# A change to a kernel

A Trainium2 kernel in raw Bass. Each change is traced through the code before it is run; then its result is given, and at the end why.

## The inputs

The reference program's inputs, by name, type and shape:

~~~text
L0_attn_x: float32 [4, 256, 256]
L0_attn_Wq: float32 [256, 256]
L0_attn_Wkv_down: float32 [64, 256]
L0_attn_Wk_up: float32 [256, 64]
L0_attn_Wv_up: float32 [256, 64]
L0_attn_Wo: float32 [256, 256]
L0_ffn_w_fc: float32 [1024, 256]
L0_ffn_w_proj: float32 [256, 1024]
~~~

## The kernel

This version passes the check below. Parts that the changes do not touch are left out, as marked.

~~~python
import concourse.bass as bass
from concourse import mybir
from contextlib import ExitStack
B, T, C, L, H, F = 4, 256, 256, 64, 16, 1024
HD = C // H
P = 128
WINDOW, SINK = 64, 4
TT_ = T // P
CC = C // P
FC = F // P
G = 4
NT = H // G
BLK = 64
VW = HD + 1
QB = 128.0
LN_EPS, FFN_EPS = 1e-5, 1e-6
BIAS_ROWS = BLK + 2 * H + SINK
# ... lines 18 to 21 left out
def layer_kernel(nc, x, wq, wkv, wku, wvu, wo, wfc, wproj, c_idf, c_idh, c_idb, c_mask0, c_mask1,
# ... lines 23 to 29 left out
    with ctx:
        def sb(name, shape, dt):
            return ctx.enter_context(nc.sbuf_tensor(name, shape, dt))
        def sem(name):
            return ctx.enter_context(nc.semaphore(name))
# ... lines 35 to 40 left out
        bias = sb("bias", [BIAS_ROWS, 2 * H + 1, P], bf16)
# ... lines 42 to 54 left out
        wqT = sb("wqT", [P, 2, CC, H, 2, HD], fp16)
        wkvT = sb("wkvT", [P, 2, CC, L], fp16)
        wkT = sb("wkT", [L, 2, H, 2, HD], fp16)
# ... lines 58 to 75 left out
        un = sb("un", [P, 2], fp32)
        xin = sb("xin", [P, TT_, C], fp32)
        st1 = sb("st1", [P, TT_, 6], fp32)
        mv1 = sb("mv1", [P, TT_, 2], fp32)
        ve1 = sb("ve1", [P, TT_], fp32)
        rs1 = sb("rs1", [P, TT_], fp32)
        xn = sb("xn", [P, TT_, C], fp32)
        st2 = sb("st2", [P, TT_, 6], fp32)
        mv2 = sb("mv2", [P, TT_, 2], fp32)
# ... lines 85 to 91 stand in the diff
        txs = sb("txs", [P, TT_, C], fp32)
        xhT = sb("xhT", [P, CC, T], fp16)
        xlT = sb("xlT", [P, CC, T], fp16)
        thT = sb("thT", [P, CC, T], fp16)
        tlT = sb("tlT", [P, CC, T], fp16)
        latH = sb("latH", [L, T], fp16)
        latL = sb("latL", [L, T], fp16)
        latSH = sb("latSH", [L, H, SINK], fp16)
        latSL = sb("latSL", [L, H, SINK], fp16)
# ... lines 101 to 108 left out
        vs32 = sb("vs32", [H * SINK, H, HD], fp32)
        VSH = sb("VSH", [H * SINK, H, VW], fp16)
        VSL = sb("VSL", [H * SINK, H, VW], fp16)
# ... lines 112 to 114 left out
        mhl = sb("mhl", [P, TT_, 2, H], bf16)
        E32 = sb("E32", [P, 4, 2, 2 * T], fp32)
        EH = sb("EH", [P, G, NT, T], fp16)
        EL = sb("EL", [P, G, NT, T], fp16)
        ES32 = sb("ES32", [H * SINK, T], fp32)
        ESH = sb("ESH", [H * SINK, T], fp16)
        ESL = sb("ESL", [H * SINK, T], fp16)
        rden = sb("rden", [P, TT_, H], fp32)
        y = sb("y", [P, TT_, C], fp32)
# ... lines 124 to 130 stand in the diff
        mvh = sb("mvh", [P, TT_, 2], fp32)
        veh = sb("veh", [P, TT_], fp32)
        rsh = sb("rsh", [P, TT_], fp32)
        ch = sb("ch", [P, TT_, F], fp32)
        t2s = sb("t2s", [P, TT_, F], fp32)
        gh = sb("gh", [P, TT_], fp32)
        ghr = sb("ghr", [P, TT_], fp32)
        ga2 = sb("ga2", [P, TT_], fp32)
        a2 = sb("a2", [P, TT_], fp32)
        t2h = sb("t2h", [P, TT_, FC, P], fp16)
        t2l = sb("t2l", [P, TT_, FC, P], fp16)
        ring = [ctx.enter_context(nc.psum_tensor(f"ring{i}", [P, 2, 512], fp32)) for i in range(3)]
        aux = ctx.enter_context(nc.psum_tensor("aux", [P, 512], fp32))
        acc = ctx.enter_context(nc.psum_tensor("acc", [P, 512], fp32))
        ps_wq, ps_wku, ps_wvu = ring[0][:, 0, :], ring[0][0:L, 1, 0:C], ring[0][0:L, 1, C:2 * C]
        ps_wkv, ps_wo = ring[1][:, 0, 0:CC * L], ring[1][:, 1, :]
        def stage(name, per):
            return sem(name), per, 0
        primed = []
        def primed_stage(name, per):
            primed.append(sem(name))
            return primed[-1], per, 1
        ld_id = sem("ld_id"); ld_const = sem("ld_const"); ld_w = [sem(f"ld_w{n}") for n in ("q", "kv", "ku", "vu", "o")]; ld_wf = sem("ld_wf"); ld_wp = sem("ld_wp")
        ld_x = stage("ld_x", 16); ld_res = stage("ld_res", 16); st_out = primed_stage("st_out", 16)
        memsets = sem("memsets")
        N_SET = 8
        N_CONST = 16 * 11
        passed = sem("passed")
        w_tr = sem("w_tr"); w_ev = sem("w_ev"); w_sq = sem("w_sq"); w_lo = sem("w_lo"); w_thr = sem("w_thr"); w_neg = sem("w_neg"); w_sqtot = sem("w_sqtot"); bounds = sem("bounds"); roots = sem("roots"); scales = sem("scales"); undo = sem("undo"); w_abs = sem("w_abs"); w_tot = sem("w_tot"); w_tern = sem("w_tern")
        dve_pro = sem("dve_pro"); means = sem("means")
        pool_pro = sem("pool_pro")
        tr_x = stage("tr_x", 1); mm_lat = stage("mm_lat", 1); mm_q = stage("mm_q", 1)
        mm_k = stage("mm_k", 1); mm_v = stage("mm_v", 1);
        xh_ok = stage("xh_ok", 1); xl_ok = stage("xl_ok", 1); th_ok = stage("th_ok", 1); tl_ok = stage("tl_ok", 1)
        lath_ok = stage("lath_ok", 2); latl_ok = stage("latl_ok", 2); qh_ok = stage("qh_ok", 1); q_ok = stage("q_ok", 1)
# ... lines 166 to 172 stand in the diff
        s2 = stage("s2", 4); s2s = primed_stage("s2s", 1); ex = primed_stage("ex", 4); exh = stage("exh", 4); el_ok = primed_stage("el_ok", 4); exs = stage("exs", 2); els = stage("els", 1)
        pv = primed_stage("pv", TT_); y_ok = stage("y_ok", TT_); tr_y = primed_stage("tr_y", 1)
        yh_ok = stage("yh_ok", 1); yl_ok = stage("yl_ok", 1); mm_wo = primed_stage("mm_wo", 1)
# ... lines 176 to 183 stand in the diff
            v = b * per + (per if k is None else k) + start
            if not isinstance(v, int) or v > start:
                eng.wait_ge(s, v)
        def wait_before(eng, st, b):
            wait(eng, st, b, 0)
        def wait_apart(eng, st, b, k=None):
            wait(eng, st, b, k)
            if not isinstance(b, int):
                eng.sem_inc(passed, 1)
        x_v = x.rearrange("b (i p) c -> b p i c", p=P)
        out_v = out.rearrange("b (i p) c -> b p i c", p=P)
        USES = (
# ... lines 196 to 199 left out
            + [("t2T", i, [(t2l_ok, i + 1)]) for i in range(TT_)]
            + [("f_v", 0, [(v_ok, 1), (vs_ok, 1)])]
# ... lines 202 to 205 left out
        AT = {(n, i): u for u, (n, i, _) in enumerate(USES)}
        def take(eng, name, i, b, back, front):
            u = AT[(name, i)]
            v, cur = u, True
            while True:
# ... lines 211 to 217 left out
                if cur and not (front if is_front else back):
# ... lines 219 to 231 left out
            return ring[u % 3]
# ... lines 233 to 241 left out
        def _(sp):
# ... lines 243 to 248 left out
            for dst, src in ((rowlo, c_rowlo), (gmask, c_gmask), (vsmask, c_vsmask), (idh, c_idh), (VSH, c_vsones),
                             (idb, c_idb), (mask0, c_mask0), (mask1, c_mask1), (msink, c_msink), (mov, c_mov),
                             (bias, c_bias)):
                view = dst[:].bitcast(mybir.dt.uint16) if dst.dtype == bf16 else dst[:]
                sp.dma_start(view, src).then_inc(ld_const, 16)
            def body(b, back, front, rows):
                if back:
                    wait_before(sp, xa_ok, b)
                    sp.dma_start(xres[:], x_v[b]).then_inc(ld_res[0], 16)
                    wait(sp, o_ok, b)
                    sp.dma_start(out_v[b], ob[:]).then_inc(st_out[0], 16)
            schedule(sp, body)
            wait(sp, st_out, B - 1)
        @block.gpsimd
        def _(pool):
            for n, (dst, v) in enumerate(((neghalf, -0.5), (wsq, 0.0), (ones, 1.0), (BDH, 0.0), (BDL, 0.0),
                                          (VH, 1.0), (VL, 0.0), (VSL, 0.0))):
# ... lines 266 to 269 left out
            def norms():
                pool.wait_ge(bounds, 1)
                nc.gpsimd.tensor_tensor(rsq[:], sq[:], neghalf[:], ALU.pow).then_inc(pool_pro, 1)
                pool.wait_ge(pool_pro, 1)
                nc.gpsimd.tensor_tensor(root[:], sq[:], rsq[:], ALU.mult).then_inc(roots, 1)
            def low_half(b, r):
                gp, tp = divmod(r, 2)
                wait(pool, ex, b, r + 1)
                wait(pool, exh, b, r + 1)
                if r == 0:
                    wait_before(pool, pv, b)
                at = (slice(None), slice(2 * gp, 2 * gp + 2), slice(2 * tp, 2 * tp + 2))
# ... lines 282 to 287 stand in the diff
                if rows:
                    wait_apart(pool, var1, n)
                    nc.gpsimd.tensor_scalar(ve1[:], mv1[:, :, 1], LN_EPS, None, ALU.add).then_inc(pool_f[0], 1)
                    wait(pool, pool_f, n, 1)
                    nc.gpsimd.tensor_tensor(rs1[:], ve1[:], neghalf[:, 0:TT_], ALU.pow).then_inc(rstd1[0], 1)
                if back:
                    for r in range(1, 4):
                        low_half(b, r)
                    wait(pool, exs, b)
                    nc.gpsimd.tensor_tensor(ESL[:], ES32[:], ESH[:], ALU.subtract).then_inc(els[0], 1)
                if front:
# ... lines 299 to 303 left out
                    nc.gpsimd.tensor_scalar(a1[:], ga1[:], gam128[:, 0:1], None, ALU.mult).then_inc(a1_ok[0], 1)
                    if not back:
                        pool.wait_ge(w_thr, 2)
                        nc.gpsimd.tensor_scalar(neg_t[:, 1], wpr_r[:].rearrange("p a k -> p (a k)"), nthr[:, 1:2], None, ALU.is_lt).then_inc(w_neg, 1)
                if back:
                    for i in range(TT_):
                        wait_apart(pool, gh_ok, b, i + 1)
                        nc.gpsimd.tensor_scalar(veh[:, i:i + 1], mvh[:, i, 1:2], FFN_EPS, None, ALU.add).then_inc(pool_b[0], 1)
                        wait(pool, pool_b, b, 3 * i + 1)
                        nc.gpsimd.tensor_tensor(rsh[:, i:i + 1], veh[:, i:i + 1], neghalf[:, 0:1], ALU.pow).then_inc(pool_b[0], 1)
# ... lines 314 to 320 stand in the diff
                    if not (back or front):
                        norms()
                    wait_apart(pool, gx_ok, n)
                    nc.gpsimd.tensor_scalar(ve2[:], mv2[:, :, 1], FFN_EPS, None, ALU.add).then_inc(pool_f[0], 1)
                    wait(pool, pool_f, n, 2)
                    nc.gpsimd.tensor_tensor(rs2[:], ve2[:], neghalf[:, 0:TT_], ALU.pow).then_inc(pool_f[0], 1)
                    wait(pool, pool_f, n, 3)
# ... lines 328 to 333 stand in the diff
            act.dma_start(wq_r[:], wq.rearrange("(c p) k -> p c k", p=P)).then_inc(ld_w[0], 16)
            act.dma_start(wkv_r[:], wkv).then_inc(ld_w[1], 16)
            act.dma_start(wvu_r[:], wvu.rearrange("(c p) k -> p c k", p=P)).then_inc(ld_w[3], 16)
            for n, w in enumerate((wq_r, wkv_r, wku_r, wvu_r, wo_r)):
                act.wait_ge(ld_w[n], 16)
                if n == 0:
                    act.wait_ge(memsets, N_SET)
                rows = w.shape[0]
                flat = w[:].rearrange("p a k -> p (a k)") if len(w.shape) == 3 else w[:]
                nc.scalar.activation(junk[0:rows, n, 0:flat.shape[1]], flat, ACT.Square, accum_out=wsq[0:rows, n, 0:1]).then_inc(w_sq, 1)
# ... lines 344 to 347 left out
            nc.scalar.activation(wkvT[:, 0], ps_wkv.rearrange("p (c l) -> p c l", c=CC), ACT.Copy, scale=sc[:, 1:2]).then_inc(w_ev, 1)
            for c in range(CC):
                nc.scalar.activation(wqT[:, 0, c, :, :, :], ps_wq[:, c * C:(c + 1) * C].rearrange("p (h e) -> p h e", h=H).unsqueeze(2).to_broadcast([P, H, 2, HD]),
                                     ACT.Copy, scale=sc[:, 0:1]).then_inc(w_ev, 1)
            act.wait_ge(w_tr, 3)
            nc.scalar.activation(woT[:, 0], ps_wo.rearrange("p (c k) -> p c k", c=CC), ACT.Copy, scale=sc[:, 4:5]).then_inc(w_ev, 1)
            def up_weights():
                nc.scalar.activation(wkT[:, 0], ps_wku.rearrange("p (h e) -> p h e", h=H).unsqueeze(2).to_broadcast([L, H, 2, HD]),
                                     ACT.Copy, scale=sc[0:L, 2:3]).then_inc(w_ev, 1)
                nc.scalar.activation(wvT[:, 0], ps_wvu, ACT.Copy, scale=sc[0:L, 3:4]).then_inc(w_ev, 1)
            def body(b, back, front, rows):
                f = b + 1
                def exponentials(r):
                    gp, tp = divmod(r, 2)
                    at = (slice(None), slice(2 * gp, 2 * gp + 2), slice(2 * tp, 2 * tp + 2))
                    src = ring[AT[("p2", r)] % 3]
# ... lines 364 to 366 left out
                    nc.scalar.activation(E32[:, r], src[:], ACT.Exp, scale=un[:, 0:1]).then_inc(ex[0], 1)
                    nc.scalar.activation(EH[at].rearrange("p g t q -> p g (t q)"), src[:], ACT.Exp, scale=un[:, 0:1]).then_inc(exh[0], 1)
                if back and rows:
                    wait(act, xn_ok, b + 1)
                    act.dma_start(xin[:], x_v[b + 2]).then_inc(ld_x[0], 16)
                if back:
                    for i in range(TT_):
                        wait(act, fc, b, i + 1)
                        if i == 0:
                            wait(act, a1_ok, b)
                            wait_before(act, t2, b)
                        nc.scalar.activation(gl[:, i, :], ring[AT[("fc", i)] % 3][:].rearrange("p a n -> p (a n)"),
                                             ACT.Gelu, scale=a1[:, i:i + 1]).then_inc(gelu[0], 1)
                if front:
                    wait(act, tr_x, f)
                    src = ring[AT[("f_tr", 0)] % 3]
                    if back:
                        wait(act, mm_q, b)
                    nc.scalar.activation(xhT[:], src[:, 0, :].rearrange("p (c t) -> p c t", c=CC), ACT.Copy).then_inc(xh_ok[0], 1)
                    if back:
                        wait(act, fc, b)
                    nc.scalar.activation(thT[:], src[:, 1, :].rearrange("p (c t) -> p c t", c=CC), ACT.Copy).then_inc(th_ok[0], 1)
                    if not back:
                        up_weights()
                if back:
                    wait(act, s2s, b)
                    wait_before(act, pv, b)
                    for e in (ES32, ESH):
                        nc.scalar.activation(e[:], aux[0:H * SINK, 0:T], ACT.Exp, scale=un[0:H * SINK, 0:1]).then_inc(exs[0], 1)
                    exponentials(0)
                    exponentials(1)
                if front:
# ... lines 399 to 401 left out
                    nc.scalar.activation(latH[:], aux[0:L, 0:T], ACT.Copy).then_inc(lath_ok[0], 1)
                    nc.scalar.activation(latSH[:], aux[0:L, 0:SINK].unsqueeze(1).to_broadcast([L, H, SINK]),
                                         ACT.Copy).then_inc(lath_ok[0], 1)
# ... lines 405 to 407 left out
                    exponentials(2)
                    exponentials(3)
                if front:
                    wait(act, mm_q, f)
                    if back:
                        wait(act, q_ok, b)
                    nc.scalar.activation(qh[:], ring[AT[("f_q", 0)] % 3][:].rearrange("p a n -> p (a n)"), ACT.Copy).then_inc(qh_ok[0], 1)
                    wait(act, mm_k, f)
                    if back:
# ... lines 417 to 429 stand in the diff
                        wait(act, pv, b)
                    else:
                        act.wait_ge(memsets, N_SET)
                    slot = ring[AT[("f_v", 0)] % 3]
                    nc.scalar.activation(VH[:, :, :, 0:HD], slot[:].rearrange("p a n -> p (a n)")[:, 0:3 * C]
                                         .rearrange("p (j h d) -> p j h d", j=3, h=H), ACT.Copy, scale=KV_SCALE).then_inc(vh_ok[0], 1)
                    if not back:
                        weights_transposed()
                if back:
# ... lines 439 to 444 stand in the diff
                    nc.scalar.activation(tern[:, 0, c * C:(c + 1) * C], wfc_r[:, c, :], ACT.Abs,
                                         accum_out=wsum[:, 0, c:c + 1]).then_inc(w_abs, 1)
            def weights_transposed():
                for c, src in enumerate((acc[:], aux[:])):
                    act.wait_ge(w_tr, 4 + c)
                    nc.scalar.activation(fcT[:, c, :], src.bitcast(fp16), ACT.Copy).then_inc(w_ev, 1)
                for j in range(2):
                    act.wait_ge(w_tr, 6 + j)
                    nc.scalar.activation(prT[:, 4 * j:4 * j + 4, :], ring[j][:, 0, :].bitcast(fp16).rearrange("p (k c) -> p k c", k=4),
                                         ACT.Copy).then_inc(w_ev, 1)
            schedule(act, body)
        @block.vector
        def _(dve):
# ... lines 458 to 465 left out
            def squared_norms():
                dve.wait_ge(w_sqtot, 1)
                nc.vector.tensor_scalar(sq[:], acc[:, 0:10].rearrange("p (a c) -> p a c", a=5)[:, :, 0], LEAST, None, ALU.max).then_inc(bounds, 1)
            def scale_factors():
                dve.wait_ge(roots, 1)
                nc.vector.tensor_scalar(sc[:], rsq[:], NORM, None, ALU.mult).then_inc(scales, 1)
                did_pro(nc.vector.tensor_scalar(rr[:, 0:1], root[:, 0:1], root[:, 2:3], 1.0 / (NORM ** 2 * HD ** 0.5), ALU.mult, ALU.mult))
                did_pro(nc.vector.tensor_scalar(rr[:, 1:2], root[:, 4:5], root[:, 3:4], NORM ** -2, ALU.mult, ALU.mult))
                settle_pro()
                nc.vector.tensor_scalar(un[:], rr[:], root[:, 1:2], 1.0 / (NORM * KV_SCALE), ALU.mult, ALU.mult).then_inc(undo, 1)
            def weight_low_halves(up):
                def low(ev, k, lo, src, hi):
                    dve.wait_ge(w_ev, ev)
                    nc.vector.scalar_tensor_tensor(out=lo, in0=src, scalar=sc[0:src.shape[0], k:k + 1], in1=hi,
                                                   op0=ALU.mult, op1=ALU.subtract).then_inc(w_lo, 1)
# ... lines 481 to 490 left out
            def weights():
                dve.wait_ge(w_tot, 1)
                did_pro(nc.vector.tensor_reduce(out=gam[:], in_=acc[:, 0:2 * FC].rearrange("p (a c) -> p a c", a=2), axis=AX.X, op=ALU.add))
                settle_pro()
                nc.vector.tensor_scalar(gam128[:], gam[:], 1.0 / (F * C * QB), None, ALU.mult).then_inc(means, 1)
                did_pro(nc.vector.tensor_scalar(thr[:], gam[:], 1.0 / (F * C), FFN_EPS, ALU.mult, ALU.add))
                settle_pro()
                nc.vector.tensor_scalar(nthr[:], thr[:], -0.5, None, ALU.mult).then_inc(w_thr, 1)
                nc.vector.tensor_scalar(thr[:], thr[:], 0.5, None, ALU.mult).then_inc(w_thr, 1)
            def weight_sums():
                dve.wait_ge(ld_wp, 16)
                nc.vector.tensor_reduce(out=wsum[:, 1, :], in_=flat(wpr_r).rearrange("p (a k) -> p a k", k=C), axis=AX.X, op=ALU.add,
                                        apply_absolute_value=True).then_inc(w_abs, 1)
            def ternary(n):
# ... lines 505 to 511 left out
                nc.vector.scalar_tensor_tensor(out=tern[:, n], in0=w, scalar=thr[:, n:n + 1], in1=neg_t[:, n],
                                               op0=ALU.is_gt, op1=ALU.subtract).then_inc(w_tern, 1)
            def body(b, back, front, rows):
                f = b + 1
                steps = {"f": 0, "b": 0}
                def did(ins, w):
                    steps[w] += 1
                    ins.then_inc((dve_f if w == "f" else dve_b)[0], 1)
                def settle(w, how=wait):
                    how(dve, dve_f if w == "f" else dve_b, b + 2 if w == "f" else b, steps[w])
                def maxima(r):
                    wait(dve, s1, f, r + 1)
                    src = ring[AT[("f_p1", r)] % 3]
# ... lines 525 to 533 left out
                def row_stats():
                    wait(dve, ld_x, n)
                    for i in range(TT_):
                        did(nc.vector.bn_stats(st1[:, i, :], xin[:, i, :]), "f")
                    settle("f", wait_apart)
                    for i in range(TT_):
                        nc.vector.bn_aggr(mv1[:, i, :], st1[:, i, :]).then_inc(var1[0], 1)
                def row_norm():
                    wait(dve, rstd1, n)
                    wait(dve, var1, n)
                    if front:
                        wait(dve, tr_x, b + 1)
                    for i in range(TT_):
                        nc.vector.tensor_scalar(xn[:, i, :], xin[:, i, :], mv1[:, i, 0:1], rs1[:, i:i + 1],
                                                ALU.subtract, ALU.mult).then_inc(xn_ok[0], 1)
                    wait(dve, xn_ok, n)
                    for i in range(TT_):
                        did(nc.vector.bn_stats(st2[:, i, :], xn[:, i, :]), "f")
                    settle("f", wait_apart)
# ... lines 553 to 562 stand in the diff
                        nc.vector.tensor_reduce(out=gx[:, i:i + 1], in_=cx[:, i, :], axis=AX.X, op=ALU.max,
                                                apply_absolute_value=True).then_inc(gx_ok[0], 1)
# ... lines 565 to 572 stand in the diff
                    nc.vector.tensor_copy(mov[BLK:BLK + 2 * H, :], aux[BLK:BLK + 2 * H, 0:T // 2].bitcast(bf16)).then_inc(mT_ok[0], 1)
                if not (back or front):
                    row_stats()
                    row_norm()
                    squared_norms()
                    row_scale()
                    scale_factors()
                    weight_low_halves(up=False)
                def hidden_centred(i):
                    wait(dve, gelu, b, i + 1)
                    for j in range(2):
                        did(nc.vector.bn_stats(sth[:, i, j, :], gl[:, i, 512 * j:512 * j + 512]), "b")
                    settle("b", wait_apart)
                    did(nc.vector.bn_aggr(mvh[:, i, :], flat(sth[:, i])), "b")
                    settle("b")
                    nc.vector.tensor_scalar(ch[:, i, :], gl[:, i, :], mvh[:, i, 0:1], None, ALU.subtract).then_inc(ch_ok[0], 1)
                def hidden_scaled(i):
                    wait(dve, ch_ok, b, i + 1)
                    if i == 0:
                        wait_before(dve, a2_ok, b)
# ... lines 593 to 595 left out
                    did(nc.vector.reciprocal(ghr[:, i:i + 1], gh[:, i:i + 1]), "b")
                    settle("b")
                    nc.vector.tensor_scalar(t2s[:, i, :], ch[:, i, :], ghr[:, i:i + 1], QB, ALU.mult, ALU.mult).then_inc(t2[0], 1)
                def hidden_low(i):
                    wait(dve, t2h_ok, b, i + 1)
                    nc.vector.tensor_tensor(t2l[:, i].rearrange("p k n -> p (k n)"), ring[AT[("t2T", i)] % 3][:].rearrange("p a n -> p (a n)"),
                                            t2h[:, i].rearrange("p k n -> p (k n)"), ALU.subtract).then_inc(t2l_ok[0], 1)
                if back:
                    hidden_centred(0)
                if front:
                    wait(dve, tr_x, f)
                    src = ring[AT[("f_tr", 0)] % 3]
                    wait(dve, xh_ok, f)
                    nc.vector.tensor_tensor(xlT[:], src[:, 0, :].rearrange("p (c t) -> p c t", c=CC), xhT[:], ALU.subtract).then_inc(xl_ok[0], 1)
                    wait(dve, th_ok, f)
                    nc.vector.tensor_tensor(tlT[:], src[:, 1, :].rearrange("p (c t) -> p c t", c=CC), thT[:], ALU.subtract).then_inc(tl_ok[0], 1)
                if front and not back:
# ... lines 613 to 615 left out
                if rows and (front or back):
                    row_stats()
                if front and not back:
                    weight_sums()
                if back:
                    hidden_centred(1)
                if front:
                    wait(dve, mm_lat, f)
                    wait(dve, lath_ok, f)
                    nc.vector.tensor_tensor(latL[:], aux[0:L, 0:T], latH[:], ALU.subtract).then_inc(latl_ok[0], 1)
                    nc.vector.tensor_tensor(latSL[:], aux[0:L, 0:SINK].unsqueeze(1).to_broadcast([L, H, SINK]), latSH[:], ALU.subtract).then_inc(latl_ok[0], 1)
                if back:
# ... lines 628 to 635 stand in the diff
                    wait(dve, qh_ok, f)
                    if not back:
                        dve.wait_ge(ld_const, N_CONST)
                        dve.wait_ge(memsets, N_SET)
                    nc.vector.scalar_tensor_tensor(out=flat(Q), in0=qh[:], scalar=rowlo[:, 0:1],
                                                   in1=ring[AT[("f_q", 0)] % 3][:].rearrange("p a n -> p (a n)"),
                                                   op0=ALU.mult, op1=ALU.add).then_inc(q_ok[0], 1)
                    wait(dve, kh_ok, f)
                    nc.vector.scalar_tensor_tensor(out=flat(KL), in0=ring[AT[("f_k", 0)] % 3][:].rearrange("p a n -> p (a n)"), scalar=KV_SCALE,
                                                   in1=flat(KH), op0=ALU.mult, op1=ALU.subtract).then_inc(kl_ok[0], 1)
                    wait(dve, kl_ok, f)
                    for d, s in ((BDH, KH), (BDL, KL)):
                        o = flat(d).rearrange("p (t n) -> p t n", t=NT)
                        o = bass.AP(o.tensor, o.offset, [o.ap[0], [P + SINK, NT], [NT * SINK, G], [1, SINK]])
                        nc.vector.tensor_tensor(o, s[:, :, 0:SINK].unsqueeze(2).to_broadcast([P, NT, G, SINK]),
                                                gmask[:].unsqueeze(1).unsqueeze(3).to_broadcast([P, NT, G, SINK]), ALU.mult).then_inc(bd_ok[0], 1)
# ... lines 652 to 655 left out
                if back:
                    for i in range(TT_):
                        wait(dve, pv, b, i + 1)
                        o = (acc if i == 0 else aux)[:, 0:H * VW].rearrange("p (h d) -> p h d", h=H)
                        did(nc.vector.reciprocal(rden[:, i, :], o[:, :, HD]), "b")
                        settle("b")
                        if i == 0:
                            wait_before(dve, tr_y, b)
                        nc.vector.tensor_tensor(y[:, i, :].rearrange("p (h d) -> p h d", h=H), o[:, :, 0:HD],
                                                rden[:, i, :].unsqueeze(2).to_broadcast([P, H, HD]), ALU.mult).then_inc(y_ok[0], 1)
                if back:
                    hidden_low(1)
                if front:
                    wait(dve, vh_ok, f)
                    nc.vector.scalar_tensor_tensor(out=VL[:, :, :, 0:HD], in0=ring[AT[("f_v", 0)] % 3][:].rearrange("p a n -> p (a n)")[:, 0:3 * C]
                                                   .rearrange("p (j h d) -> p j h d", j=3, h=H), scalar=KV_SCALE, in1=VH[:, :, :, 0:HD],
                                                   op0=ALU.mult, op1=ALU.subtract).then_inc(v_ok[0], 1)
                    wait(dve, mm_v, f)
                    nc.vector.scalar_tensor_tensor(out=vs32[:], in0=ring[AT[("f_v", 0)] % 3][0:H * SINK, 1, C:2 * C].rearrange("p (h d) -> p h d", h=H), scalar=KV_SCALE,
                                                   in1=vsmask[:].unsqueeze(2).to_broadcast([H * SINK, H, HD]), op0=ALU.mult, op1=ALU.mult).then_inc(vs_ok[0], 1)
                if back:
# ... lines 677 to 693 stand in the diff
                    nc.vector.tensor_reduce(out=flat(smx), in_=ring[AT[("f_p1", 5)] % 3][:, 0, 512 - TT_ * H * SINK:512].rearrange("p (h s) -> p h s", s=SINK),
                                            axis=AX.X, op=ALU.max).then_inc(red1s[0], 1)
                    wait(dve, red1, f)
                    wait(dve, red1s, f)
                    nc.vector.tensor_tensor(flat(mm), flat(mx), flat(smx), ALU.max).then_inc(mm_ok[0], 1)
                    wait(dve, mm_ok, f)
                    if back:
                        wait(dve, mT, b)
                    nc.vector.tensor_scalar(mhl[:, :, 0, :], mm[:], -1.0, None, ALU.mult).then_inc(m_ok[0], 1)
# ... lines 703 to 721 stand in the diff
                assert not back or steps["b"] == DB, steps
            schedule(dve, body)
        @block.tensor
        def _(pe):
            def flat(t):
                return t.rearrange("p a n -> p (a n)")
            pe.wait_ge(ld_id, 16)
            pe.wait_ge(ld_w[0], 16)
            for c in range(CC):
# ... lines 731 to 747 left out
            nc.tensor.matmul(acc[:, 0:10], ones[:], flat(wsq), start=True, stop=True).then_inc(w_sqtot, 1)
            N_EV, N_LO = 6, 9
            HALVES = ((0, 0), (0, 1), (1, 0))
            def weight_totals():
                pe.wait_ge(w_abs, FC + 1)
                pe.wait_ge(bounds, 1)
                nc.tensor.matmul(acc[:, 0:2 * FC], ones[:], flat(wsum), start=True, stop=True).then_inc(w_tot, 1)
            def first_ternary():
# ... lines 756 to 758 left out
                for c, dst in enumerate((acc[:], aux[:])):
# ... lines 760 to 763 left out
            def second_ternary():
                wait(pe, red1, 0)
                pe.wait_ge(w_tern, 2)
                for j in range(2):
                    for k in range(4):
                        for c in range(CC):
                            last = nc.tensor.transpose(ring[j][:, 0, :].bitcast(fp16)[:, k * C + c * P:k * C + (c + 1) * P],
# ... lines 771 to 773 left out
            def body(b, back, front, rows):
                f = b + 1
                def slot(name, i=0):
                    return take(pe, name, i, b, back, front)
# ... lines 778 to 814 left out
                def transposed_rows():
                    s = slot("f_tr")
                    wait(pe, xn_ok, f)
                    for c in range(CC):
                        for i in range(TT_):
                            nc.tensor.transpose(s[:, 0, c * T + i * P:c * T + (i + 1) * P], xn[:, i, c * P:(c + 1) * P], idf[:])
                    wait(pe, tx_ok, f)
                    for c in range(CC):
                        for i in range(TT_):
                            last = nc.tensor.transpose(s[:, 1, c * T + i * P:c * T + (i + 1) * P], txs[:, i, c * P:(c + 1) * P], idf[:])
                    last.then_inc(tr_x[0], 1)
                def latents():
                    wait(pe, xh_ok, f)
                    wait(pe, xl_ok, f)
                    if not back:
                        pe.wait_ge(w_lo, 1)
                    if back:
                        wait(pe, exs, b)
                    for n, (x_half, w_half) in enumerate(HALVES):
                        for c in range(CC):
                            last = nc.tensor.matmul(aux[0:L, 0:T], wkvT[:, w_half, c, :], (xhT, xlT)[x_half][:, c, :],
                                                    start=(n == 0 and c == 0), stop=(n == 2 and c == CC - 1))
                    last.then_inc(mm_lat[0], 1)
# ... lines 838 to 844 stand in the diff
                    last.then_inc(mT[0], 1)
                    fc_tile(1)
                    if front:
                        transposed_rows()
                    wait(pe, mT_ok, b); wait(pe, kl_ok, b)
                    nc.tensor.matmul(aux[:, 0:T], bias[:, 2 * H, :], mov[:], start=True, stop=False, skip_group_check=True)
                    for t in range(NT):
                        for K in (BDH, BDL):
                            last = nc.tensor.matmul(aux[:, 0:T], K[:, t, :], Q[:, t, :], start=False,
                                                    stop=(t == NT - 1 and K is BDL), skip_group_check=True)
                    last.then_inc(s2s[0], 1)
                    for r in range(4):
                        gp, tp = divmod(r, 2)
                        s = slot("p2", r)
                        for j in range(2):
                            for a in range(2):
                                hm = NT * (2 * gp + a) + 2 * tp + j
                                nc.tensor.matmul(s[:, a, T * j:T * j + BLK], bias[:, hm, :], mov[:, 0:BLK],
                                                 start=(j == 0), stop=False, skip_group_check=True)
                                nc.tensor.matmul(s[:, a, T * j + BLK:T * j + T], bias[:, H + hm, :], mov[:, BLK:T],
# ... lines 865 to 874 left out
                        if front and r == 2:
                            latents()
                if front:
# ... lines 878 to 903 left out
                def hidden_transposed(i):
                    wait(pe, t2, b, i + 1)
                    s = slot("t2T", i)
                    for k in range(FC):
                        last = nc.tensor.transpose(s[:, k // 4, (k % 4) * P:(k % 4 + 1) * P], t2s[:, i, k * P:(k + 1) * P], idf[:])
                    last.then_inc(tr_h[0], 1)
                def values(probs, probs_sink, parts_v, first):
                    for i, o in ((0, acc), (1, aux)):
# ... lines 912 to 918 left out
                                for w, _ in parts_v:
                                    last = nc.tensor.matmul(o[p0:p0 + m, h * VW:(h + 1) * VW], probs[:, g, t, q0:q0 + m], w[:, v, h, :],
                                                            start=False, stop=not first, skip_group_check=True)
                        if not first:
                            last.then_inc(pv[0], 1)
                if front:
                    q_products()
                    k_products()
                    if not back:
                        weight_totals()
                if back:
# ... lines 930 to 936 stand in the diff
                    hidden_transposed(1)
                    wait(pe, els, b)
                    wait(pe, el_ok, b)
                    values(EL, ESL, ((VH, VSH),), False)
                if front:
                    s = slot("f_v")
                    for j in range(3):
                        for n, (l_half, w_half) in enumerate(HALVES):
                            last = nc.tensor.matmul(s[:, j // 2, (j % 2) * C:(j % 2 + 1) * C], (latH, latL)[l_half][:, BLK * j:BLK * j + P],
# ... lines 946 to 950 left out
                if front and not back:
                    first_ternary()
                if back:
                    wait(pe, y_ok, b)
                    for c in range(CC):
                        for i in range(TT_):
                            last = nc.tensor.transpose(aux[:, c * T + i * P:c * T + (i + 1) * P], y[:, i, c * P:(c + 1) * P], idf[:])
                    last.then_inc(tr_y[0], 1)
                for i in range(TT_):
                    if back:
                        wait(pe, t2h_ok, b, i + 1)
                        wait(pe, t2l_ok, b, i + 1)
                        for k in range(FC):
                            for src in (t2h, t2l):
                                last = nc.tensor.matmul(acc[:, i * C:(i + 1) * C], src[:, i, k, :], prT[:, k, :],
                                                        start=(k == 0 and src is t2h), stop=(k == FC - 1 and src is t2l), skip_group_check=True)
                        last.then_inc(pr[0], 1)
                    if i == 1 and back:
                        wait(pe, yh_ok, b)
                        wait(pe, yl_ok, b)
                        for j in range(TT_):
                            for n, (y_half, w_half) in enumerate(HALVES):
                                for c in range(CC):
                                    last = nc.tensor.matmul(aux[:, j * C:(j + 1) * C], (yhT, ylT)[y_half][:, c, j * P:(j + 1) * P], woT[:, w_half, c, :],
                                                            start=(n == 0 and c == 0), stop=(n == 2 and c == CC - 1), skip_group_check=True)
                        last.then_inc(mm_wo[0], 1)
                    if front:
                        for r in range(3 * i, 3 * i + 3):
                            window_scores(r)
                if front and not back:
                    second_ternary()
            schedule(pe, body)
def shape_constants():
# ... lines 984 to 997 left out
    bias = np.zeros((BIAS_ROWS, 2 * H + 1, P), np.float32)
    for hm in range(H):
        bias[0:BLK, hm] = mask[0:BLK, 0:P]
        bias[0:BLK, H + hm] = mask[BLK:P, 0:P]
        for n in (hm, H + hm):
            bias[BLK + hm, n] = bias[BLK + H + hm, n] = 1.0
        bias[BLK + hm, 2 * H, hm * SINK:(hm + 1) * SINK] = 1.0
        bias[BLK + H + hm, 2 * H, hm * SINK:(hm + 1) * SINK] = 1.0
        for s in range(SINK):
            bias[BLK + 2 * H + s, 2 * H, hm * SINK + s] = MASKED
    k["c_bias"] = bf16_bits(bias)
# ... lines 1009 to 1013 left out
    k["c_rowlo"] = -((p % 32) >= HD).astype(np.float32)[:, None]
# ... lines 1015 to 1019 left out
    k["c_vsones"][:, :, HD] = own
# ... lines 1021 to 1037 left out
~~~

## The check

Each version is built for the chip and then run in the instruction-level simulator with its race detector on. The run must end, and the outputs must be finite and agree with the reference within bounds. A version can fail by a data race, a semaphore race, a deadlock, NaN or inf, wrong values, a read of memory that it has not written, or a refusal by the build. The simulator fills memory that was never written with NaN and refuses most reads of bytes that still belong to an earlier tile.

## Change 1, to the kernel above

~~~diff
--- before.py
+++ after.py
@@ -85,7 +85,9 @@
         ve2 = sb("ve2", [P, TT_], fp32)
         rs2 = sb("rs2", [P, TT_], fp32)
         cx = sb("cx", [P, TT_, C], fp32)
+        nmx = sb("nmx", [P, TT_], fp32)
         gx = sb("gx", [P, TT_], fp32)
+        gxq = sb("gxq", [P, TT_], fp32)
         gxr = sb("gxr", [P, TT_], fp32)
         ga1 = sb("ga1", [P, TT_], fp32)
         a1 = sb("a1", [P, TT_], fp32)
@@ -124,7 +126,9 @@
         yhT = sb("yhT", [P, CC, T], fp16)
         ylT = sb("ylT", [P, CC, T], fp16)
         xres = sb("xres", [P, TT_, C], fp32)
+        att = sb("att", [P, TT_, C], fp32)
         xat = sb("xat", [P, TT_, C], fp32)
+        ffn = sb("ffn", [P, TT_, C], fp32)
         ob = sb("ob", [P, TT_, C], fp32)
         gl = sb("gl", [P, TT_, F], fp32)
         sth = sb("sth", [P, TT_, 2, 6], fp32)
@@ -166,7 +170,7 @@
         kh_ok = stage("kh_ok", 1); kl_ok = stage("kl_ok", 1); bd_ok = stage("bd_ok", 2)
         vh_ok = stage("vh_ok", 1); v_ok = stage("v_ok", 1); vs_ok = stage("vs_ok", 3)
         var1 = stage("var1", TT_); rstd1 = stage("rstd1", 1); xn_ok = stage("xn_ok", TT_)
-        gx_ok = stage("gx_ok", TT_); tx_ok = stage("tx_ok", TT_); a1_ok = stage("a1_ok", 1)
+        nmx_ok = stage("nmx_ok", 1); cx_ok = stage("cx_ok", TT_); gx_ok = stage("gx_ok", TT_); gxq_ok = stage("gxq_ok", 1); tx_ok = stage("tx_ok", TT_); a1_ok = stage("a1_ok", 1)
         pool_f = stage("pool_f", 4)
         s1 = stage("s1", 6); red1 = stage("red1", 6); red1s = stage("red1s", 1)
         mm_ok = stage("mm_ok", 1); m_ok = stage("m_ok", 2); mT = stage("mT", 1); mT_ok = stage("mT_ok", 1)
@@ -176,8 +180,8 @@
         fc = stage("fc", TT_); gelu = primed_stage("gelu", TT_); ch_ok = stage("ch_ok", TT_); t2 = primed_stage("t2", TT_); gh_ok = stage("gh_ok", TT_)
         tr_h = stage("tr_h", TT_); t2h_ok = stage("t2h_ok", TT_); t2l_ok = primed_stage("t2l_ok", TT_)
         pr = primed_stage("pr", TT_); a2_ok = primed_stage("a2_ok", TT_); pool_b = stage("pool_b", 6)
-        xa_ok = primed_stage("xa_ok", TT_); o_ok = primed_stage("o_ok", TT_)
-        DF, DB = 9, 10
+        att_ok = primed_stage("att_ok", 1); ffn_ok = primed_stage("ffn_ok", TT_); xa_ok = primed_stage("xa_ok", 1); o_ok = primed_stage("o_ok", 1)
+        DF, DB = 7, 10
         dve_f = stage("dve_f", DF); dve_b = stage("dve_b", DB)
         def wait(eng, st, b, k=None):
             s, per, start = st
@@ -282,6 +286,7 @@
                 nc.gpsimd.tensor_tensor(EL[at].rearrange("p g t q -> p g (t q)"), E32[:, r],
                                         EH[at].rearrange("p g t q -> p g (t q)"), ALU.subtract).then_inc(el_ok[0], 1)
             def body(b, back, front, rows):
+                f = b + 1
                 n = b + 2
                 if back:
                     low_half(b, 0)
@@ -314,7 +319,7 @@
                         wait(pool, pool_b, b, 3 * i + 2)
                         nc.gpsimd.tensor_tensor(ga2[:, i:i + 1], rsh[:, i:i + 1], gh[:, i:i + 1], ALU.mult).then_inc(pool_b[0], 1)
                         if i == 0:
-                            wait_before(pool, o_ok, b)
+                            wait_before(pool, ffn_ok, b)
                         wait_apart(pool, pool_b, b, 3 * i + 3)
                         nc.gpsimd.tensor_scalar(a2[:, i:i + 1], ga2[:, i:i + 1], gam128[:, 1:2], None, ALU.mult).then_inc(a2_ok[0], 1)
                 if rows:
@@ -328,6 +333,21 @@
                     if front:
                         wait(pool, a1_ok, n - 1)
                     nc.gpsimd.tensor_tensor(ga1[:], rs2[:], gx[:], ALU.mult).then_inc(pool_f[0], 1)
+                if front:
+                    if back:
+                        wait(pool, pv, b)
+                    wait_apart(pool, vs_ok, f, 1)
+                    nc.gpsimd.tensor_copy(VSH[:, :, 0:HD], vs32[:]).then_inc(vs_ok[0], 1)
+                    wait(pool, vs_ok, f, 2)
+                    nc.gpsimd.tensor_tensor(VSL[:, :, 0:HD], vs32[:], VSH[:, :, 0:HD], ALU.subtract).then_inc(vs_ok[0], 1)
+                if back:
+                    wait(pool, ffn_ok, b)
+                    wait(pool, att_ok, b)
+                    wait(pool, ld_res, b)
+                    nc.gpsimd.tensor_tensor(xat[:], att[:], xres[:], ALU.add).then_inc(xa_ok[0], 1)
+                    wait(pool, xa_ok, b)
+                    wait_before(pool, st_out, b)
+                    nc.gpsimd.tensor_tensor(ob[:], ffn[:], xat[:], ALU.add).then_inc(o_ok[0], 1)
             schedule(pool, body)
         @block.scalar
         def _(act):
@@ -417,13 +437,20 @@
                         wait(act, s2s, b)
                     nc.scalar.activation(KH[:].rearrange("p t n -> p (t n)"), ring[AT[("f_k", 0)] % 3][:].rearrange("p a n -> p (a n)"),
                                          ACT.Copy, scale=KV_SCALE).then_inc(kh_ok[0], 1)
-                if back:
-                    for i in range(TT_):
-                        wait(act, tr_h, b, i + 1)
-                        if i == 0:
-                            wait_before(act, pr, b)
-                        nc.scalar.activation(t2h[:, i].rearrange("p k n -> p (k n)"), ring[AT[("t2T", i)] % 3][:].rearrange("p a n -> p (a n)"),
-                                             ACT.Copy).then_inc(t2h_ok[0], 1)
+                def hidden_high(i):
+                    wait(act, tr_h, b, i + 1)
+                    if i == 0:
+                        wait_before(act, pr, b)
+                    nc.scalar.activation(t2h[:, i].rearrange("p k n -> p (k n)"), ring[AT[("t2T", i)] % 3][:].rearrange("p a n -> p (a n)"),
+                                         ACT.Copy).then_inc(t2h_ok[0], 1)
+                if back:
+                    hidden_high(0)
+                if back and rows:
+                    wait(act, nmx_ok, b + 2)
+                    for i in range(TT_):
+                        nc.scalar.activation(cx[:, i, :], xn[:, i, :], ACT.Identity, bias=nmx[:, i:i + 1]).then_inc(cx_ok[0], 1)
+                if back:
+                    hidden_high(1)
                 if front:
                     wait(act, mm_v, f)
                     if back:
@@ -439,6 +466,26 @@
                     wait(act, tr_y, b)
                     wait_before(act, mm_wo, b)
                     nc.scalar.activation(yhT[:], aux[:].rearrange("p (c t) -> p c t", c=CC), ACT.Copy).then_inc(yh_ok[0], 1)
+                def ffn_scaled(i):
+                    wait(act, pr, b, i + 1)
+                    wait(act, a2_ok, b, i + 1)
+                    if i == 0:
+                        wait_before(act, o_ok, b)
+                    nc.scalar.activation(ffn[:, i, :], acc[:, i * C:(i + 1) * C], ACT.Copy, scale=a2[:, i:i + 1]).then_inc(ffn_ok[0], 1)
+                if back:
+                    wait(act, pr, b)
+                    ffn_scaled(0)
+                    ffn_scaled(1)
+                if back and rows:
+                    n = b + 2
+                    wait(act, gxq_ok, n)
+                    wait(act, tr_x, f)
+                    for i in range(TT_):
+                        nc.scalar.activation(txs[:, i, :], cx[:, i, :], ACT.Copy, scale=gxq[:, i:i + 1]).then_inc(tx_ok[0], 1)
+                if back:
+                    wait(act, mm_wo, b)
+                    wait_before(act, xa_ok, b)
+                    nc.scalar.activation(att[:], aux[:].rearrange("p (i c) -> p i c", i=TT_), ACT.Copy, scale=un[:, 1:2]).then_inc(att_ok[0], 1)
             def weights():
                 act.wait_ge(ld_wf, 16)
                 for c in range(FC):
@@ -553,10 +600,14 @@
                     for i in range(TT_):
                         did(nc.vector.bn_aggr(mv2[:, i, :], st2[:, i, :]), "f")
                     settle("f")
+                    nc.vector.tensor_scalar(nmx[:], mv2[:, :, 0], -1.0, None, ALU.mult).then_inc(nmx_ok[0], 1)
                 def row_scale():
-                    for i in range(TT_):
-                        did(nc.vector.tensor_scalar(cx[:, i, :], xn[:, i, :], mv2[:, i, 0:1], None, ALU.subtract), "f")
-                    settle("f")
+                    if back:
+                        wait(dve, cx_ok, n)
+                    else:
+                        for i in range(TT_):
+                            nc.vector.tensor_scalar(cx[:, i, :], xn[:, i, :], mv2[:, i, 0:1], None, ALU.subtract).then_inc(cx_ok[0], 1)
+                        wait(dve, cx_ok, n)
                     if front:
                         wait(dve, pool_f, b + 1)
                     for i in range(TT_):
@@ -565,8 +616,11 @@
                     wait(dve, gx_ok, n)
                     did(nc.vector.reciprocal(gxr[:], gx[:]), "f")
                     settle("f")
-                    for i in range(TT_):
-                        nc.vector.tensor_scalar(txs[:, i, :], cx[:, i, :], gxr[:, i:i + 1], QB, ALU.mult, ALU.mult).then_inc(tx_ok[0], 1)
+                    nc.vector.tensor_scalar(gxq[:], gxr[:], QB, None, ALU.mult).then_inc(gxq_ok[0], 1)
+                    if not back:
+                        wait(dve, gxq_ok, n)
+                        for i in range(TT_):
+                            nc.vector.tensor_scalar(txs[:, i, :], cx[:, i, :], gxq[:, i:i + 1], None, ALU.mult).then_inc(tx_ok[0], 1)
                 if back:
                     wait(dve, mT, b)
                     wait_before(dve, s2s, b)
@@ -628,8 +682,6 @@
                     hidden_scaled(1)
                 if rows and (front or back):
                     row_norm()
-                if rows and back:
-                    row_scale()
                 if front and not back:
                     weights()
                 if front:
@@ -677,17 +729,13 @@
                     wait(dve, yh_ok, b)
                     wait_before(dve, mm_wo, b)
                     nc.vector.tensor_tensor(ylT[:], aux[:].rearrange("p (c t) -> p c t", c=CC), yhT[:], ALU.subtract).then_inc(yl_ok[0], 1)
+                if rows and back:
+                    row_scale()
                 if front:
                     for r in range(3):
                         maxima(r)
                     if not back:
                         ternary(1)
-                if back:
-                    wait(dve, mm_wo, b)
-                    wait(dve, ld_res, b)
-                    for i in range(TT_):
-                        nc.vector.scalar_tensor_tensor(out=xat[:, i, :], in0=aux[:, i * C:(i + 1) * C], scalar=un[:, 1:2],
-                                                       in1=xres[:, i, :], op0=ALU.mult, op1=ALU.add).then_inc(xa_ok[0], 1)
                 if front:
                     for r in range(3, 6):
                         maxima(r)
@@ -703,19 +751,6 @@
                     wait(dve, m_ok, f, 1)
                     nc.vector.scalar_tensor_tensor(out=mhl[:, :, 1, :], in0=mm[:], scalar=-1.0, in1=mhl[:, :, 0, :],
                                                    op0=ALU.mult, op1=ALU.subtract).then_inc(m_ok[0], 1)
-                if back:
-                    wait(dve, xa_ok, b)
-                    wait_before(dve, st_out, b)
-                    for i in range(TT_):
-                        wait(dve, pr, b, i + 1)
-                        wait(dve, a2_ok, b, i + 1)
-                        nc.vector.scalar_tensor_tensor(out=ob[:, i, :], in0=acc[:, i * C:(i + 1) * C], scalar=a2[:, i:i + 1],
-                                                       in1=xat[:, i, :], op0=ALU.mult, op1=ALU.add).then_inc(o_ok[0], 1)
-                if front:
-                    wait(dve, vs_ok, f, 1)
-                    nc.vector.tensor_copy(VSH[:, :, 0:HD], vs32[:]).then_inc(vs_ok[0], 1)
-                    wait(dve, vs_ok, f, 2)
-                    nc.vector.tensor_tensor(VSL[:, :, 0:HD], vs32[:], VSH[:, :, 0:HD], ALU.subtract).then_inc(vs_ok[0], 1)
                 if rows and front and not back:
                     row_scale()
                 assert not rows or steps["f"] == DF, steps
@@ -838,7 +873,7 @@
                 if back:
                     fc_tile(0)
                     wait(pe, m_ok, b)
-                    wait_before(pe, xa_ok, b)
+                    wait_before(pe, att_ok, b)
                     for i in range(TT_):
                         last = nc.tensor.transpose(aux[BLK:BLK + 2 * H, 0:T // 2].bitcast(bf16)[:, i * P:(i + 1) * P],
                                                    mhl[:, i].rearrange("p a h -> p (a h)"), idb[:])
@@ -930,7 +965,7 @@
                     hidden_transposed(0)
                     wait(pe, exs, b)
                     wait(pe, exh, b)
-                    wait_before(pe, o_ok, b)
+                    wait_before(pe, ffn_ok, b)
                     if front:
                         wait(pe, latl_ok, f)
                     values(EH, ESH, ((VH, VSH), (VL, VSL)), True)
~~~

### Trace

1. Hunks in order.
- New SBUF `nmx`, `gxq` [P, 2] fp32, and `att`, `ffn` [P, 2, 256] fp32.
- New semaphores `nmx_ok`, `cx_ok`, `gxq_ok`, `att_ok`, `ffn_ok`. `xa_ok` and `o_ok` go from per 2 to per 1, and `DF` from 9 to 7.
- GpSimd: gains `f`, waits `ffn_ok` before `a2`, and takes over `VSH`/`VSL`, `xat` and `ob`.
- ScalarE: `hidden_high` is split around `cx`; `ffn`, `txs` and `att` are added.
- VectorE: writes `nmx` and `gxq`; in back bodies `row_scale` moves after `ylT`; the `xat`, `ob` and `VSH` blocks go.
- TensorE: guards `aux` by `att_ok` and `acc` by `ffn_ok`.

2. Legality and space. The new tensors' own bytes are 2 × 2048 + 16 per partition; the total cannot be formed because many allocations are left out. GpSimd touches only SBUF in the new lines (`vs32`, `VSH`, `VSL`, `att`, `xres`, `ffn`, `xat`, `ob`). The Trainium skill's PSUM page forbids GpSimd any PSUM operand, and both PSUM reads go through ScalarE into `att` and `ffn`. `aux[:]` has 512 fp32 columns, which is 2 × 256. `Identity` takes a [P, 1] fp32 bias and `Copy` a [P, 1] scale, both forms that ACTIVATE offers.

3. Counts. VectorE "f" steps are two `bn_stats` on `xin`, two on `xn`, two `bn_aggr` into `mv2`, and one reciprocal: 7, equal to `DF`. The two `cx` steps now count on `cx_ok`. `vs_ok` keeps three increments. For primed stages, `wait_before(..., 0)` gives v = 1 = start and is skipped, and `wait(pool, xa_ok, 0)` gives 2, one prime plus one GpSimd increment. `ffn_ok` at b=0 needs 3: prime plus two.

4. `cx` and `nmx`. Could `cx_ok` be met by the wrong engine? VectorE writes n=0 and n=1 (values 1 to 4); ScalarE starts at n=2 (5 and 6), after `wait(act, nmx_ok, b + 2)`. That increment follows `row_norm`, which waited `tr_x` for b+1; TensorE issues that after `wait(pe, tx_ok, f)`, so row n-1's readers of `cx` for `txs` are finished, on either engine. Its `gx` readers finished by VectorE's `wait(dve, gx_ok, n)`. `nmx` itself is rewritten only after VectorE passed `wait(dve, cx_ok, n)` for the preceding row, which also protects `xn` from being overwritten under ScalarE.

5. `gxq` and `txs`. At n=0 and 1 VectorE waits its own `gxq_ok` and writes `txs`; the n=1 write follows `wait(dve, tr_x, b + 1)` in `row_norm`. From n=2 ScalarE waits `gxq_ok` and `tr_x` f. The later rewrite of `gxq` is past the `tr_x` of the earlier row, hence past its `tx_ok`. The factor 128 is a power of two, so folding it first changes no result materially.

6. `mv2` and `gx`. GpSimd reads `mv2` into `ve2` late in a body. Can the next `row_norm` overwrite it? That waits `rstd1` n, which GpSimd issues in the next body after `pool_f` waits of the old one. `gx` is protected by `wait(dve, pool_f, b + 1)`. Both close.

7. `VSH`. At b=-1, can the `c_vsones` DMA still be writing it? GpSimd waits `vs_ok` at 3·0+1 = 1; VectorE issues that after `dve.wait_ge(ld_const, N_CONST)` and the memset wait earlier in the same front part. At b=0, `wait(pool, pv, b)` covers both `values` passes, since `pv` is incremented in the second. `VSL` waits for `vs_ok` at 3f+2. `vs32` is rewritten by VectorE after `mm_v` of the next row. The `f_v` matmuls stand after that body's `values`, which read `VSH` and `VSL`; the line where TensorE waits for full `vs_ok` is left out. The printed counts remain three, so such a wait still means both halves were written.

8. `ffn` and `acc`. ScalarE waits full `pr`, then `a2_ok`, so TensorE is not writing the `acc` bank during the read. TensorE next writes `acc` in `values` after `wait_before(pe, ffn_ok, b)`. `a2` is rewritten after the same semaphore. `ffn` at b=1 waits `o_ok` v = 2, which GpSimd raises after reading it at b=0.

9. `att`, `aux`, `xat`, `ob`. `att` waits `mm_wo`; the next writer of `aux` is the `mhl` transpose after `wait_before(pe, att_ok, b)`. `att` is rewritten after `xa_ok`. `xat` is rewritten only after `ffn_ok` b, which followed `o_ok` b-1, so the old `ob` add is done. `ob` waits `st_out`; the output DMA waits `o_ok`. `xres` is reloaded after `xa_ok`, and GpSimd waits `ld_res` first.

10. Removed VectorE waits. VectorE no longer waits `a2_ok` b at the end of the body. Does `hidden_centred(0)` at b+1 overwrite `mvh` while GpSimd reads it for `veh`? It waits `gelu` b+1; ScalarE issues that after `ffn_scaled`, which waited `a2_ok` b, itself after `veh`. The removed `pr` wait mattered to `t2l`: `hidden_low` waits `t2h_ok`, and `hidden_high(0)` has `wait_before(act, pr, b)`. `ylT` keeps its own `mm_wo` wait.

11. Deadlock, steady body b=0.
- ScalarE passes `hidden_high(0)`, then needs `nmx_ok` 2 from `row_norm`, which needs `rstd1`, raised early by GpSimd, and `tr_x`.
- VectorE's `row_norm` stands before the value and `ylT` work and needs nothing from the later ScalarE code. `cx` and `hidden_high(1)` then proceed.
- `ylT` needs `yhT`, issued by ScalarE before `ffn_scaled`.
- ScalarE's wait for full `pr` needs window scores 0 to 2 in between. These need ring slots freed by VectorE's earlier evacuations; scores 3 to 5, which need `maxima`, come after the `pr` and `mm_wo` groups.
- `row_scale` needs only `cx_ok` and the earlier row's `pool_f`, so `gxq_ok` arrives and ScalarE reaches `att`.
- GpSimd's `gx_ok` wait comes after `a2` is issued, so `ffn_scaled` is not held by it.

12. Deadlock, ends. At b=-1 GpSimd waits `gx_ok` for n=1 before `VSH`; VectorE's `row_scale` there stands at the end and no longer waits for `vs_ok`. The `w_neg` compare for `ternary(1)` precedes that wait. At b=2 there is no `rows`, and at b=3 no `front`; the guarded lines vanish on both producer and consumer sides.

13. Weighing. No fault follows from the printed lines. The riskiest new access is GpSimd's late read of `mvh` against VectorE's next write, closed by `wait(act, a2_ok, b, i + 1)` ahead of the next `gelu`; next is `vs32` across engines, which rests on an unprinted TensorE wait. A pass is the forecast, with some doubt left for the unprinted `schedule` and register use.

Verdict before the run: it passes the check (chance of passing: 82 in 100).

### Result

The version failed with a data race.

~~~text
RaceCondition: Single-core race (core 0)
READ(VSH) without proper synchronization with prior op WRITE(VSH) which is Pool instruction #28, but this READ is only synchronized with Pool instructions through #24.
Prior Instruction I-155 :  PL TensorCopy wait:S[vs_ok]>=1 out=[dt.float16@VSH_set:[[272, 64], [17, 16], [1, 16]]] in=[dt.float32@vs32_set:[[256, 64], [1, 256]]]  update:S[vs_ok]++1
Current Instruction I-1614 :  PE Matmult wait:S[latl_ok]>=R[PE_tmp_1379] out=[dt.float32@acc_set:[[512, 128], [1, 272]]] in=[dt.float16@VSH_set:[[272, 64], [1, 272]], dt.float16@ESH_set:[[256, 64], [1, 128]]] start_tensor_calc=True stop_tensor_calc=False tile_size=(64, 128) tile_position=(0, 0) 
~~~

## Trying a fix

Pool #28, I-155, is the `VSH` copy of row 0: its own wait is `vs_ok` >= 1. I-1614 is the matmul opening a group in `acc`, with `VSH` and `ESH`, in the first `values` pass; its printed wait is `latl_ok`, and it knows Pool only through #24. VectorE raises `latl_ok`. While VectorE wrote `VSH` and `VSL`, that wait covered the writes of the preceding body. The change moved them to GpSimd, after which no printed TensorE wait covers them: the `USES` entry for `f_v` asks for one `vs_ok`, only `vs32`. `VSL` has the same gap, and so has VectorE's next `vs32` write, ordered only by `mm_v`. TensorE must count all three `vs_ok` of row b before `values`; that one place covers both passes and, through `mm_v`, `vs32`.

~~~diff
--- before.py
+++ after.py
@@ -966,4 +966,5 @@
                     wait(pe, exs, b)
                     wait(pe, exh, b)
+                    wait(pe, vs_ok, b)
                     wait_before(pe, ffn_ok, b)
                     if front:
~~~

`wait(pe, vs_ok, b)` asks for 3b + 3, the last being GpSimd's `VSL` write, which follows its `VSH` copy. GpSimd issues both in body b-1 without needing TensorE's body b, so no cycle appears. The next increments follow `mm_v` or `pv`, which TensorE raises after this wait, so they cannot race with it. No space is added. What remains is a second race hidden behind this one, or something in the left-out lines. Chance of passing: 85 in 100.

The patched version passed the check.

The patched version passed in the simulator, though it was not run on a chip. The patch cures the race: the first pass now waits for both writes that it reads. Two claims are too wide: "no printed TensorE wait covers them" and that the next `vs32` write has the same gap. `wait(pe, els, b)` follows later GpSimd work, so it already covered the second pass and, through `mm_v`, the `vs32` rewrite.

## Why change 1 failed

A reader on another engine is ordered after a compute write by a wait, direct or through a chain of waits, for an increment raised with that write or with a later compute instruction on the engine which now makes it. The Trainium skill's overview says engines run in parallel and synchronise only through semaphores, so a chip could multiply stale `VSH`; no such loss was run on a chip. Before the change `wait(pe, mT_ok, b)`, on later VectorE work, covered the copy in every back body, including the last, which has no `latl_ok` wait.

The trace in hindsight. Step 7 went wrong. It checked the earlier writer of `VSH` (the `c_vsones` DMA) and its earlier readers (through `pv`), then disposed of the next reader with "the line where TensorE waits for full `vs_ok` is left out", assuming that such a wait exists and serves `values`. The lines from `hidden_transposed(0)` to `values(EH, ESH, ...)` are all printed and have no `vs_ok`.

Step 10 listed waits that VectorE lost, but not the order that its removed `VSH` block had given to TensorE through `mT_ok`. Step 13 ranked `mvh` first and then `vs32`, which it rested on an unprinted TensorE wait; the printed `wait(pe, els, b)` ahead of `mm_v` already closes `vs32`. The risk was `VSH` and `VSL` in the first pass, and the trace named no fault. Step 3 was also wrong, without effect on the result, that `wait_before(..., 0)` is skipped at b=0: the register in I-1614's wait shows that `b` is no Python integer in that body, so the wait is issued and the prime meets it.

To carry over. When a write moves to another engine, find the wait in front of each reader and check that it follows, directly or through other waits, the write on the new engine. A reader may have been covered only by a later product of the old engine.
